# A change to a kernel

A Trainium2 kernel in raw Bass. Each change is traced through the code before it is run; then its result is given, and at the end why.

## The inputs

The reference program's inputs, by name, type and shape:

~~~text
x: float32 [32, 128, 1024]
ctx_4096: float32 [32, 128, 1024]
L0_xattn_Wq: float32 [128, 128]
L0_xattn_bq: float32 [128]
L0_xattn_Wk: float32 [128, 128]
L0_xattn_bk: float32 [128]
L0_xattn_Wv: float32 [128, 128]
L0_xattn_bv: float32 [128]
L0_xattn_Wo: float32 [128, 128]
L0_xattn_bo: float32 [128]
L0_xattn_gn_w: float32 [128]
L0_xattn_gn_b: float32 [128]
L1_xattn_Wq: float32 [1024, 1024]
L1_xattn_Aq: float32 [1024, 16]
L1_xattn_Bq: float32 [16, 1024]
L1_xattn_Wk: float32 [1024, 256]
L1_xattn_Ak: float32 [1024, 16]
L1_xattn_Bk: float32 [16, 256]
L1_xattn_Wv: float32 [1024, 256]
L1_xattn_Av: float32 [1024, 16]
L1_xattn_Bv: float32 [16, 256]
L1_xattn_Wo: float32 [1024, 1024]
L1_xattn_Ao: float32 [1024, 16]
L1_xattn_Bo: float32 [16, 1024]
~~~

## The kernel

This version passes the check below. Parts that the changes do not touch are left out, as marked.

~~~python
from contextlib import ExitStack
import concourse.bass as bass
from concourse import mybir
F32 = mybir.dt.float32
F32R = mybir.dt.float32r
BF16 = mybir.dt.bfloat16
ALU = mybir.AluOpType
ACT = mybir.ActivationFunctionType
AX_X = mybir.AxisListType.X
P = 128
BANK = 512
DMA = 16
def xattn_two_layers(nc, x, ctx_4096, Wq0, bq0, Wk0, bk0, Wv0, bv0, Wo0, bo0, gn_w, gn_b,
                     Wq, Aq, Bq, Wk, Ak, Bk, Wv, Av, Bv, Wo, Ao, Bo, out):
    B, E, L = x.shape
    HID = Wq.shape[1]
    KV = Wk.shape[1]
    R = Aq.shape[1]
    NC = HID // P
    HALF = HID // 2
    H0, D0 = 8, E // 8
    NH, HD = 32, HID // 32
    NKV = KV // HD
    GROUP = NH // NKV
    GQ = P // HD
    NQ = NKV // GQ
    HEADS = GQ * GROUP
    RING = 3
    HALVES = B * NQ
    GB = 4
    NG = B // GB
# ... lines 32 to 35 left out
    SCORE1 = float(HD) ** -0.5
# ... lines 37 to 39 left out
    with ExitStack() as ctx:
        end = nc.sbuf_usable_end
        start = (nc.sbuf_base + 63) // 64 * 64
        at = [start]
        def sb(name, shape, dt=F32):
            size = 4
            for n in shape[1:]:
                size *= n
            a = at[0]
            at[0] = a + (size + 31) // 32 * 32
            assert at[0] <= end, (name, at[0], end)
            return nc.alloc_sbuf_tensor_at(name, shape, dt, offset=a)
# ... lines 52 to 58 stand in the diff
        wo_dram = scratch("wo_dram", (PRODUCTS, P, 2, GROUP, BANK))
# ... lines 60 to 74 left out
        h_out = [sb(f"h_out{i}", [P, L]) for i in range(2)]
        kv_sb = [sb(f"kv_sb{i}", [P, 2 * KV]) for i in range(2)]
        kT_sb = [sb(f"kT_sb{i}", [P, NQ, 2, P], F32R) for i in range(2)]
        w_raw = [sb(f"w_raw{i}", [P, BANK]) for i in range(2)]
# ... lines 79 to 117 left out
        w_end, at[0] = at[0], at[0] - 4 * (NC * P + HID)
        w_raw += [sb(f"w_raw{i}", [P, BANK]) for i in (2, 3)]
        w_mix = sb("w_mix", [P, BANK])
        assert at[0] <= w_end
        at[0] = w_place
# ... lines 123 to 127 left out
        SCORE_ROWS, STACK_ROWS, LSE_ROWS = slice(0, 3 * HD), slice(0, 3 * HD + 2), slice(3 * HD, 3 * HD + 2)
        PIECE = 2 * GROUP * BANK * 4
        at[0] = shared
# ... lines 131 to 140 stand in the diff
        probT = sb("probT", [P, PROBS, BANK])
# ... lines 142 to 145 left out
        maxes = sb("maxes", [P, GB * GB * NQ, GQ, GROUP])
        sums = sb("sums", [P, GB * GB * NQ, GQ, GROUP])
        v_in = sb("v_in", [P, 2, GQ, HD])
        negs = sb("negs", [P, RING, GQ])
        at[0] = last_place
        lse_first = sb("lse_first", [P, GB, 2, P])
        at[0] = late_place
# ... lines 153 to 159 left out
        at[0] = hT_place + PIECE
        for m in range(2, 6):
# ... lines 162 to 167 stand in the diff
        def bank(i):
            return banks[i // 2][:, i % 2 * BANK:(i % 2 + 1) * BANK]
        def f32(ap):
            return ap.bitcast(F32)
        wqT0, wkT0, woT0 = (w0T[:, i, :] for i in range(3))
        S = {n: ctx.enter_context(nc.semaphore(n)) for n in (
            "const", "y_in0", "y_in1", "x_in0", "x_in1", "w_raw0", "w_raw1", "w_raw2", "w_raw3", "w0_in", "lora_in_kv", "lora_in_q", "lora_in_o",
            "wkv_in0", "wkv_in1", "lora_stack_kv", "lora_stack_q", "lora_stack_o", "lora_turn", "lora_hi", "lora_aT",
            "w0_turn", "bias_spread", "w0T", "bqk", "bq_scaled", "score_bias",
            "prep_mm", "prep_merged", "prep_hi", "wkv_lo_pool", "wkv_lo_dve", "prep_lo",
            "o_mix", "o_hi", "o_lo", "wo_out0", "wo_out1",
# ... lines 179 to 196 left out
        FIRST_Q, FIRST_O = NC, NC + 2 * NC
# ... lines 198 to 203 left out
        def raw_of(n):
            return (n - FIRST_Q) % 2 if n < FIRST_O else (n - FIRST_O) % 4
# ... lines 206 to 212 stand in the diff
            m, c, half = units[n]
# ... lines 214 to 216 left out
            hi, lo = (wq[:, half * GROUP:(half + 1) * GROUP, part, c, :].rearrange(
                "p j (g d) -> p g j d", g=GQ) for part in range(2))
# ... lines 219 to 231 stand in the diff
        piece_at = {(m, c): e for e, (m, c, _, _) in enumerate(PIECES)}
# ... lines 233 to 256 left out
        QUERY_SLOTS = 4 * NC * NG
        STEP = 16
        END = QUERY_SLOTS + STEP * PAIRS
# ... lines 260 to 266 stand in the diff
        SCORE_UNITS = HALVES * GROUP
        score_slot, score_at, log_slot, log_steps = {}, {}, {}, set()
        rest = 0
        for w in range(FIRST_SCORES, END):
            n = len(score_slot)
# ... lines 272 to 295 stand in the diff
            return log_at.get(w - after)
# ... lines 297 to 304 left out
        turn_at = {i - 4: i for i in range(4, 8)}
# ... lines 306 to 310 left out
        last_in = {}
# ... lines 312 to 320 stand in the diff
            where = 5 + n % 3 if n < EARLY_SCORES else 6 + n % 2
# ... lines 322 to 325 left out
        def out_bank(pair, m):
# ... lines 327 to 333 stand in the diff
            score_place[n] = n % 8 if score_slot[n] < FIRST_STACK_LAST else n % GROUP
# ... lines 335 to 339 left out
        def again_stack(k):
# ... lines 341 to 357 stand in the diff
            soonest = max(soonest, log_slot[chunk] + LOG_OUT + 1, again_slot(GQ * (k - 1) - 1) + 1 if k >= 2 else 0)
            again_load_at.setdefault(soonest, []).append(k)
        def score_column(k):
            return k % (GB * GB * NQ)
# ... lines 362 to 374 left out
        def tensor_program(pe):
# ... lines 376 to 488 left out
            def turn_h(i):
                b, half = divmod(i, 2)
                if turn_freed[i]:
                    pe.wait_ge(S["hT_lo"], turn_freed[i])
                elif turn_bank(i) == 3:
                    pe.wait_ge(S["gram_m"], B)
                    pe.wait_ge(S["gram_h"], B)
                else:
                    pe.wait_ge(S["kv"], B)
                pe.wait_ge(S[f"h_in{b % 2}"], DMA * (b // 2 + 1))
                for c in range(GROUP):
                    m = pe.transpose(bank(turn_bank(i))[:, c * P:(c + 1) * P],
                                     h_in[b % 2][:, (GROUP * half + c) * P:(GROUP * half + c + 1) * P], ident[:])
                m.then_inc(S["hT_mm"], 1)
            def project_first(w):
                both, quarter = divmod(w, 4)
# ... lines 505 to 512 stand in the diff
                        m = pe.matmul(bank(u)[:, 2 * both * P:2 * (both + 1) * P], wq[:, u, part, c, :], hT[1][:, both, of, c, :],
# ... lines 514 to 516 left out
            def project_q(w):
                u, quarter = divmod(w, 4)
                group, block = divmod(u, NC)
                if quarter == 0:
                    pe.wait_ge(S["hT_lo"], 8 * (group + 1))
# ... lines 522 to 529 left out
            def project_o(pair, m, part):
# ... lines 531 to 556 left out
                for c in (2 * part, 2 * part + 1):
                    for of, w in ((0, 0), (0, 1), (1, 0)):
                        mm = pe.matmul(out_bank(pair, m), op[m][:, of, c, :], wo[m][:, w, c, :],
                                       start=c == 0 and of == 0 and w == 0, stop=c == GROUP - 1 and of == 1)
# ... lines 561 to 587 stand in the diff
                    first = columns.start + i * GB * NQ
# ... lines 589 to 660 left out
            turn_k(B - 1)
# ... lines 662 to 667 stand in the diff
                    project_q(w)
                else:
# ... lines 670 to 676 stand in the diff
                if w == 1:
# ... lines 678 to 685 left out
        def scalar_program(act):
# ... lines 687 to 714 left out
                    act.wait_ge(S["prep_merged"], FIRST_O + 4 * c + tile + 1)
                act.copy(o_split[e % 2][:, 0, :], piece_tile(e)).then_inc(S["o_hi"], 1)
# ... lines 717 to 747 left out
            def softmax0(b):
                act.wait_ge(S["s_neg"], b + 1)
                act.activation(att[:], att[:], ACT.Exp, bias=att_stat[:, 1:2], scale=1.0,
                               accum_out=att_stat[:, 2:3]).then_inc(S["s_exp"], 1)
            def evacuate_n1(b):
                if b:
                    act.wait_ge(S["mix_mm"], b)
                act.wait_ge(S["n1_mm"], b + 1)
                act.copy(n1[:], small["n1", b][:, 0:P]).then_inc(S["n1"], 1)
            def write_h(b):
                if b >= 2:
                    act.wait_ge(S[f"h_out{b % 2}"], DMA * (b // 2))
                act.wait_ge(S["gbi"], b + 1)
# ... lines 761 to 772 stand in the diff
                for name in ("gram_mm", "kv_mm", "ysum", "x_hi", "x_lo"):
                    act.wait_ge(S[name], B - 1 if i < 4 else B)
                act.wait_ge(S["yT_mm"], 2 * (B - 1) if i < 4 else 2 * B)
# ... lines 776 to 791 stand in the diff
                act.activation(part, part, ACT.Ln).then_inc(S["ln"], 1)
            def probabilities(n):
# ... lines 794 to 797 left out
                if n >= PROBS:
                    act.wait_ge(S["pv_mm"], (n - PROBS) // GQ + 1)
# ... lines 800 to 828 left out
            for b in range(B):
                last = b == B - 1
# ... lines 831 to 833 left out
                if b and units_of(b - 1) and units_of(b - 1)[-1] < FIRST_O:
# ... lines 835 to 861 stand in the diff
                for n in units_of(b)[:-1]:
# ... lines 863 to 866 left out
            for w in range(END + 1):
# ... lines 868 to 874 left out
                if w - 1 in turn_at and turn_at[w - 1] < 8:
                    round_hT(turn_at[w - 1])
# ... lines 877 to 883 stand in the diff
                if w in score_at:
                    exponents(score_at[w])
        def vector_program(dve):
            def stack_lora(m):
                for half in range(2):
# ... lines 889 to 891 left out
                    dve.tensor_tensor(dst[32:64, :], ps[32:64, :], f32(dst[32:64, :]), ALU.subtract).then_inc(S["lora_aT"], 1)
# ... lines 893 to 972 left out
            def split_hT(i):
                hi, lo = hT_tile(i)
                if i >= 8:
                    b = i // 2
                    if i == 8:
                        dve.wait_ge(S["kv_mm"], B)
                    if b % GB == 0 and i % 2 == 0 and b >= 2 * GB:
                        dve.wait_ge(S["q_mm"], NC * (b // GB - 1))
                    dve.wait_ge(S["hT_mm"], i + 1)
                    dve.tensor_scalar(hi, turned(i), 1.0, None, ALU.mult).then_inc(S["hT_hi"], 1)
                dve.wait_ge(S["hT_hi"], i + 1)
                dve.tensor_tensor(lo, turned(i), f32(hi), ALU.subtract).then_inc(S["hT_lo"], 1)
            def rest_kT(b):
                dve.wait_ge(S["kT_hi"], b + 1)
# ... lines 987 to 1010 stand in the diff
                dve.wait_ge(S["max"], n + 1)
                dve.tensor_scalar(negs[:, n % RING, :], largest, -SCORE1, None, ALU.mult).then_inc(S["neg"], 1)
            def log_sums(chunk):
                part, top = (t[:, log_columns(chunk), :, :].rearrange("p h g j -> p (h g j)") for t in (sums, maxes))
                dve.wait_ge(S["max"], GROUP * GB * NQ * (LOG_GROUPS[chunk][-1] + 1))
                dve.wait_ge(S["ln"], chunk + 1)
# ... lines 1017 to 1030 stand in the diff
                dve.tensor_tensor(lo.bitcast(F32R), rows, hi, ALU.subtract).then_inc(S["lse_lo"], 1)
            def split_op(pair, m):
                tile, made = {0: (c_sb[:, 0, :], 0), 1: (c_sb[:, 1, :], 0), 2: (s2_sb[:], 2), 3: (c_sb[:, 2, :], 3),
                              4: (c_sb[:, 0, :], 1), 5: (c_sb[:, 1, :], 4), 6: (c_sb[:, 3, :], 0)}[m]
                if made:
                    dve.wait_ge(S["comb"], 4 * pair + made)
                else:
                    dve.wait_ge(S["c"], 4 * pair + {0: 1, 1: 2, 6: 4}[m])
# ... lines 1039 to 1048 stand in the diff
                dve.wait_ge(S["op_hi"], PRODUCTS * pair + m + 1)
                dve.tensor_tensor(op_part(m, 1), tile, f32(op_part(m, 0)), ALU.subtract).then_inc(S["op_lo"], 1)
            def combine(pair, which):
                a11, a12, a21, a22 = (c_sb[:, i, :] for i in range(4))
                if which == 1:
                    dve.wait_ge(S["c"], 4 * pair + 4)
                    dve.wait_ge(S["op_lo"], PRODUCTS * pair + 1)
# ... lines 1056 to 1063 stand in the diff
                    dve.tensor_tensor(s2_sb[:], a22, a11, ALU.subtract).then_inc(S["comb"], 1)
# ... lines 1065 to 1067 left out
                else:
                    dve.wait_ge(S["op_lo"], PRODUCTS * pair + 2)
                    dve.wait_ge(S["comb"], 4 * pair + 3)
                    dve.tensor_tensor(a12, a12, s2_sb[:], ALU.subtract).then_inc(S["comb"], 1)
# ... lines 1072 to 1143 left out
            for b in range(B):
# ... lines 1145 to 1158 left out
                rest_yT(b + 1, 1)
# ... lines 1160 to 1168 stand in the diff
                if b < 2:
# ... lines 1170 to 1224 left out
        def gpsimd_program(pool):
# ... lines 1226 to 1245 left out
            def prep_rest(n):
# ... lines 1247 to 1275 stand in the diff
                                   ALU.subtract).then_inc(S["o_lo"], 1)
            def power(b):
                pool.wait_ge(S["ve"], b + 1)
                pool.tensor_tensor(rstd, ve, minus_half[:], ALU.pow).then_inc(S["pow"], 1)
            def stack_lora(m):
# ... lines 1281 to 1288 left out
                pool.tensor_tensor(lora_b[m][64:96, :], lora_b3[m][64:96, :], f32(lora_b[m][64:96, :]),
                                   ALU.subtract).then_inc(stack, 1)
# ... lines 1291 to 1293 left out
            for b in range(B):
                pool.wait_ge(S["x_hi"], b + 1)
                pool.tensor_tensor(x_lo[:], x_in[b % 2][:], f32(x_hi[:]), ALU.subtract).then_inc(S["x_lo"], 1)
                if b and units_of(b - 1) and units_of(b - 1)[-1] < FIRST_O:
# ... lines 1298 to 1320 stand in the diff
            pool.memset(k_stack[LSE_ROWS, :, :, :].bitcast(F32), -1.0).then_inc(S["stack_ones"], 1)
        def sync_program(sp):
            def load_lora_a(m):
                for a, first, b, col in factors[m]:
                    if m == "o":
                        rows = a.rearrange("(q g j d) r -> q g d j r", q=NQ, g=GQ, j=GROUP)
# ... lines 1327 to 1353 left out
            def load_raw(n):
                if n >= N_UNITS:
                    return
                m, c, half = units[n]
                of = slice(half * BANK, (half + 1) * BANK)
                i = raw_of(n)
                if FIRST_Q + 2 <= n < FIRST_O + 2:
                    sp.wait_ge(S["prep_lo"], n - 2 - FIRST_Q + 1)
                elif FIRST_O + 2 <= n < FIRST_O + 4:
                    sp.wait_ge(S["lora_stack_o"], 5)
                    sp.wait_ge(S["lora_aT"], LORA_AT["o"] + 2)
                elif n >= FIRST_O + 4:
                    before = (n - FIRST_O) // 4 - 1
                    sp.wait_ge(S["o_mix"], 4 * before + (1, 2, 3, 4)[i])
                    sp.wait_ge(S["o_lo"], piece_at[(0, 4, 5, 1)[i], before] + 1)
                if m == "q":
# ... lines 1370 to 1377 stand in the diff
            def write_pieces(i):
                for e in MADE[i]:
                    m, c, _, _ = PIECES[e]
                    sp.wait_ge(S["o_lo"], e + 1)
                    sp.dma_start(wo_dram[m, :, :, c, :], f32(o_split[e % 2][:])).then_inc(S[f"wo_out{e % 2}"], DMA)
            def finish_blocks(i):
                write_pieces(i)
# ... lines 1385 to 1392 stand in the diff
            def write_kv(b):
# ... lines 1394 to 1441 stand in the diff
                group, of = divmod(k, GB * NQ)
                chunk = [group in groups for groups in LOG_GROUPS].index(True)
                if k >= 2:
                    sp.wait_ge(S["st_mm"], GQ * (k - 1))
                else:
                    sp.wait_ge(S["sc_mm"], TWO_STACKS)
# ... lines 1448 to 1455 stand in the diff
                                 S[f"again_in{k % 2}"], DMA)
                if k >= 2:
                    sp.wait_ge(S["pv_mm"], k - 1)
                sp.dma_start(v_in[:, k % 2, :, :], v_dram[b][:, q * P:(q + 1) * P].rearrange(
# ... lines 1460 to 1466 stand in the diff
            WO_LOADS = {LAST_TURN + 1: (0, NC * (NG - 1)), LAST_TURN + 3: (1, NC * (NG - 1)), LAST_TURN + 9: (2, NC * NG - 6),
# ... lines 1468 to 1474 left out
            def load_block(pair, i):
                if pair >= PAIRS:
                    return
# ... lines 1478 to 1489 stand in the diff
                sp.wait_ge(S["o"], READS * pair + BLOCK_DONE[i])
                sp.dma_start(out[b][:, of], h_blk[i][:]).then_inc(S[f"out{i}"], DMA)
# ... lines 1492 to 1514 left out
            for b in range(B):
                load_y(b + 2)
                load_x(b + 1)
                if b == B - 3:
                    sp.wait_ge(S["prep_mm"], FIRST_O)
# ... lines 1520 to 1523 left out
                if b == 4:
                    load_raw(FIRST_O + 2)
# ... lines 1526 to 1539 stand in the diff
                if w == 4:
# ... lines 1541 to 1543 left out
                if w - 2 in turn_at and turn_at[w - 2] % 2 and turn_at[w - 2] >= 8:
                    b = turn_at[w - 2] // 2 + 2
# ... lines 1546 to 1557 stand in the diff
                for k in score_keys_at.get(w, ()):
# ... lines 1559 to 1561 left out
                for k in again_load_at.get(w, ()):
# ... lines 1563 to 1569 stand in the diff
                    load_block(0, 2)
# ... lines 1571 to 1611 left out
def kernel(**inputs):
# ... lines 1613 to 1617 left out
    for name in _INS:
        a = np.ascontiguousarray(inputs[name])
        arrays[f"in_{name}"] = a
        args.append(nc.dram_tensor(f"in_{name}", a.shape, mybir.dt.from_np(a.dtype), kind="ExternalInput").ap())
# ... lines 1622 to 1626 left out
~~~

## The check

Each version is built for the chip and then run in the instruction-level simulator with its race detector on. The run must end, and the outputs must be finite and agree with the reference within bounds. A version can fail by a data race, a semaphore race, a deadlock, NaN or inf, wrong values, a read of memory that it has not written, or a refusal by the build. The simulator fills memory that was never written with NaN and refuses most reads of bytes that still belong to an earlier tile. The race detector takes semaphore waits and drains, with what follows from them, as order. Queue order serves between TensorE's matmuls and transposes, except in the row-tile case below; on another engine it does not order a compute instruction's write after an earlier compute instruction's read, whatever the distance. It also counts as data races, when nothing orders them, two engines on one PSUM bank and 32-partition quadrant, reads included; two matmuls from different row tiles of one tiling mode into one bank and quadrant; and two Pool instructions in which different Q7 cores both read or both write the same 16 partitions, the cores being counted from each operand's start partition. A wait on an engine's compute instruction covers its earlier compute instructions. Most reads of SBUF or PSUM bytes last written under another tensor's name are refused, padding included.

## Change 1, to the kernel above

~~~diff
--- before.py
+++ after.py
@@ -52,7 +52,7 @@
         def scratch(name, shape, dt=F32):
             return nc.dram_tensor(name, shape, dt, kind="Internal").ap()
         h_dram = scratch("h_dram", (B, P, HID))
-        k_dram = scratch("k_dram", (HALVES, P, 3, P))
+        k_dram = scratch("k_dram", (HALVES, 3 * HD, GQ, P))
         q_dram = scratch("q_dram", (HALVES, P, 3, GROUP * P))
         lse_dram = scratch("lse_dram", (NG, P, 2, P))
         v_dram = scratch("v_dram", (B, P, KV))
@@ -131,10 +131,7 @@
         hT_place = at[0]
         hT = [sb(f"hT{i}", [P, 2, 2, NC, 2 * P], F32R) for i in range(2)]
         q_place = at[0]
-        q_part = [sb(f"q_part{i}", [P, 2, BANK], F32R) for i in range(2)]
-        s2_sb = sb("s2_sb", [P, BANK])
-        h_blk = [sb(f"h_blk{i}", [P, BANK]) for i in range(2)]
-        lse_rows = sb("lse_rows", [P, 2, 2, P])
+        q_part = [sb(f"q_part{i}", [P, 2, GB, 2, P], F32R) for i in range(2)]
         q_stack = [sb(f"q_stack{i}", [3 * HD + 2, GQ, GROUP, P], F32R) for i in range(RING)]
         k_stack = sb("k_stack", [3 * HD + 2, 4, GQ, P], F32R)
         PROBS = 5
@@ -162,6 +159,10 @@
             op[m] = sb(f"op{m}", [P, 2, GROUP, P], F32R)
         assert at[0] == hT_place + 2 * PIECE
         at[0] = q_place
+        s2_sb = sb("s2_sb", [P, BANK])
+        h_blk = [sb(f"h_blk{i}", [P, BANK]) for i in range(2)]
+        lse_rows = sb("lse_rows", [P, 1, 2, P])
+        at[0] = q_place + 4 * 2 * GB * 2 * P
         op[6] = sb("op6", [P, 2, GROUP, P], F32R)
         h_blk += [sb(f"h_blk{i}", [P, BANK]) for i in (2, 3)]
         banks = [ctx.enter_context(nc.psum_tensor(f"bank{i}", [P, 2 * BANK], F32)) for i in range(4)]
@@ -206,7 +207,7 @@
         def raw_in(n):
             if n < FIRST_O:
                 return DMA * ((n - FIRST_Q) // 2 + 1)
-            return (DMA * NC if raw_of(n) < 2 else 0) + DMA * GQ * ((n - FIRST_O) // 4 + 1)
+            return (DMA * NC if raw_of(n) < 2 else 0) + DMA * ((n - FIRST_O) // 4 + 1)
         def raw_piece(n):
             return wkv_raw[:, units[n][1], :] if n < FIRST_Q else w_raw[raw_of(n)][:]
         def prep_parts(n):
@@ -219,13 +220,11 @@
             return raw.rearrange("p (g j d) -> p g j d", g=GQ, j=GROUP), hi, lo
         PIECES = []
         MADE = {}
-        for i in range(4 * GROUP + 1):
+        for i in range(4 * GROUP + 2):
             c, member = divmod(i, 4)
-            made = {0: [(0, c, 0, 0)], 1: [(3, c, 4, 4 * c + 1)], 2: [(5, c, 2, 0), (4, c, 1, 4 * c + 2)],
-                    3: [(1, c, 3, 0), (2, c, 4, 4 * c + 3)]}[member]
-            made = made if c < GROUP else []
-            if member == 0 and c:
-                made = made + [(6, c - 1, 4, 4 * c)]
+            made = {0: [(2, c - 1, 4, 4 * c - 1), (0, c, 0, 0)], 1: [(6, c - 1, 4, 4 * c)],
+                    2: [(3, c, 4, 4 * c + 1), (5, c, 2, 0)], 3: [(4, c, 1, 4 * c + 2), (1, c, 3, 0)]}[member]
+            made = [piece for piece in made if 0 <= piece[1] < GROUP]
             MADE[i] = range(len(PIECES), len(PIECES) + len(made))
             PIECES += made
         N_PIECES = len(PIECES)
@@ -260,7 +259,7 @@
         PRODUCT_SLOTS = {i: (m, part) for m, both in enumerate(((0, 1), (2, 3), (4, 5), (7, 8), (9, 10), (11, 12), (13, 15)))
                          for part, i in enumerate(both)}
         AHEAD = 19
-        FIRST_SCORES, LAST_TURN = 40, QUERY_SLOTS - 4 * NC
+        FIRST_SCORES, LAST_TURN, LAST_EARLY = 24, QUERY_SLOTS - 4 * NC, QUERY_SLOTS - AHEAD - 5
         def step_of(w):
             return divmod(w - QUERY_SLOTS, STEP)
         LOG_GROUPS = ((0, 1, 2, 3), (4, 5), (6,), (7,))
@@ -272,24 +271,24 @@
             pair, i = step_of(w)
             chunk = len(log_slot)
             if chunk < len(LOG_GROUPS) and n >= GB * NQ * GROUP * (LOG_GROUPS[chunk][-1] + 1):
-                if chunk == 0:
+                if w < QUERY_SLOTS:
                     log_slot[chunk] = w
-                    rest = w + 8
+                    rest = w + (4 if chunk else 8)
                 elif i == 0:
                     log_slot[chunk] = w + 7
                     log_steps.add(pair)
             if n == SCORE_UNITS or w < rest:
                 continue
-            if w < LAST_TURN:
-                take = w % 16 != 15 and (n % GROUP or w < LAST_TURN - 5)
+            if w < LAST_EARLY:
+                take = True
             elif w < QUERY_SLOTS:
-                take = w % 2 == 0
+                take = w % 4 == 0
             else:
-                take = i in range(9 if pair in log_steps else 1, STEP, 2)
+                take = i % 3 == 1 and (i > 9 or pair not in log_steps)
             if take:
                 score_slot[n] = w
                 score_at[w] = n
-        assert len(score_slot) == SCORE_UNITS and len(log_slot) == len(LOG_GROUPS)
+        assert log_slot[1] < QUERY_SLOTS - AHEAD and len(score_slot) == SCORE_UNITS and len(log_slot) == len(LOG_GROUPS)
         log_at = {w: chunk for chunk, w in log_slot.items()}
         LOG_ADD, LOG_TURN, LOG_ROWS, LOG_OUT = 2, 5, 6, 7
         def log_chunk(w, after):
@@ -312,9 +311,13 @@
         for i in range(2 * B):
             turn_freed[i] = last_in.get(turn_bank(i), -1) + 1
             last_in[turn_bank(i)] = i
+        def score_half(n):
+            group, of = divmod(n // GQ, GB * NQ)
+            q, b = divmod(of, GB)
+            return NQ * (GB * group + b) + q
         def score_bank(n):
-            return bank(5 + n % 3 if score_slot[n] < LAST_TURN else 6 + n % 2)
-        EARLY_SCORES = sum(w < LAST_TURN for w in score_slot.values())
+            return bank(5 + n % 3 if score_slot[n] < LAST_EARLY else 6 + n % 2)
+        EARLY_SCORES = sum(w < LAST_EARLY for w in score_slot.values())
         score_freed = {}
         last_in = {}
         for n in range(SCORE_UNITS):
@@ -327,7 +330,7 @@
             return bank(2 if m in (0, 4) else (m in (2, 5)) ^ (pair % 2))
         READS = 11
         BLOCK_DONE = (2, 10, 8, 11)
-        FIRST_STACK_LAST = LAST_TURN - 8
+        FIRST_STACK_LAST = LAST_EARLY - 4
         score_place, place_freed = {}, {}
         last_in = {}
         for n in range(SCORE_UNITS):
@@ -341,17 +344,16 @@
             return q_stack[1 + k % 2]
         def queries_out(k):
             b, q = divmod(k, NQ)
-            return NC * (b // GB) + GROUP * q + GROUP - 1
+            return (NC * (b // GB) + GROUP * q + GROUP) // 2 - 1
         score_load_at, score_keys_at, again_load_at = {}, {}, {}
         soonest = 0
         for n in range(SCORE_UNITS):
-            k, member = divmod(n, GROUP)
-            soonest = max(soonest, 4 * queries_out(k) + 6)
+            soonest = max(soonest, 8 * queries_out(score_half(n)) + 10)
             if place_freed[n]:
                 soonest = max(soonest, score_slot[place_freed[n] - 1] + 1)
             score_load_at.setdefault(soonest, []).append(n)
-            if member == 0:
-                score_keys_at.setdefault(max(soonest, score_slot[n - 5] + 1) if n >= 8 else soonest, []).append(k)
+            if n % GQ == 0:
+                score_keys_at.setdefault(max(soonest, score_slot[n - 5] + 1) if n >= 8 else soonest, []).append(n // GQ)
         soonest = score_slot[TWO_STACKS - 1] + 1
         for k in range(HALVES):
             chunk = [k // (GB * NQ) in groups for groups in LOG_GROUPS].index(True)
@@ -505,8 +507,8 @@
                 if w == 0:
                     pe.wait_ge(S["yT_lo"], 2 * B)
                     pe.wait_ge(S["prep_lo"], 2 * NC)
-                if quarter == 0:
-                    pe.wait_ge(S["hT_lo"], 4 * (both + 1))
+                if quarter < 2:
+                    pe.wait_ge(S["hT_lo"], 4 * both + 3 + quarter)
                 u = quarter // 2
                 for c in range(quarter % 2 * GROUP, quarter % 2 * GROUP + GROUP):
                     for part, of in ((0, 0), (1, 0), (0, 1)):
@@ -561,27 +563,29 @@
                 if part == 1:
                     mm.then_inc(S["o_mm"], 1)
             def scores(n):
-                k, member = divmod(n, GROUP)
+                k, g = divmod(n, GQ)
                 place = score_place[n]
                 if n == 0:
                     pe.wait_ge(S["h"], B)
                     pe.wait_ge(S["kT"], B)
                     pe.wait_ge(S["ve"], B)
-                if member == 0:
+                if g == 0:
                     pe.wait_ge(S[f"score_keys{k % 2}"], DMA * (k // 2 + 1))
                 pe.wait_ge(S[f"score_in{place}"], place_in(n))
                 if score_freed[n]:
                     pe.wait_ge(S["exp"], GQ * score_freed[n])
-                for g in range(GQ):
-                    m = pe.matmul(score_bank(n)[:, g * P:(g + 1) * P], q_stack[place // GROUP][SCORE_ROWS, g, member, :],
+                for j in range(GROUP):
+                    m = pe.matmul(score_bank(n)[:, j * P:(j + 1) * P], q_stack[place // GQ][SCORE_ROWS, g, j, :],
                                   k_stack[SCORE_ROWS, k % 2, g, :], start=True, stop=True)
                 m.then_inc(S["sc_mm"], 1)
             def turn_log(chunk):
                 before = sum(len(groups) for groups in LOG_GROUPS[:chunk])
                 columns = log_columns(chunk)
                 pe.wait_ge(S["lse"], chunk + 1)
-                if chunk:
+                if chunk >= 2:
                     pe.wait_ge(S["c"], sum(w <= log_slot[chunk] + LOG_TURN for w in context_at))
+                elif chunk:
+                    pe.wait_ge(S["lse_lo"], chunk)
                 else:
                     pe.wait_ge(S["hT_lo"], turn_freed[8])
                 for i in range(len(LOG_GROUPS[chunk])):
@@ -662,6 +666,8 @@
             for w in range(END):
                 if w in score_at:
                     scores(score_at[w])
+                if w < 4:
+                    turn_h(turn_at[w])
                 if w < 8:
                     project_first(w)
                 elif w < QUERY_SLOTS:
@@ -670,7 +676,7 @@
                     pair, i = step_of(w)
                     if i in PRODUCT_SLOTS:
                         project_o(pair, *PRODUCT_SLOTS[i])
-                if w in turn_at:
+                if w >= 4 and w in turn_at:
                     turn_h(turn_at[w])
                 if w == 0:
                     mean_product(B - 1)
@@ -761,12 +767,12 @@
                 act.activation(h_out[b % 2][:], banks[2][:], ACT.Identity, bias=gbi, scale=gsc).then_inc(S["h"], 1)
             def evacuate_kv(b):
                 if b >= 2:
-                    act.wait_ge(S[f"kv_out{b % 2}"], 3 * DMA * (b // 2))
+                    act.wait_ge(S[f"kv_out{b % 2}"], 7 * DMA * (b // 2))
                 act.wait_ge(S["kv_mm"], b + 1)
                 act.copy(kv_sb[b % 2][:], bank(2)).then_inc(S["kv"], 1)
             def evacuate_kT(b):
                 if b >= 2:
-                    act.wait_ge(S[f"kv_out{b % 2}"], 3 * DMA * (b // 2))
+                    act.wait_ge(S[f"kv_out{b % 2}"], 7 * DMA * (b // 2))
                 act.wait_ge(S["kT_mm"], b + 1)
                 act.copy(kT_sb[b % 2][:, :, 0, :], small["kT", b][:, 0:KV].rearrange("p (q t) -> p q t", q=NQ)).then_inc(S["kT_hi"], 1)
             def round_hT(i):
@@ -776,16 +782,16 @@
                 act.wait_ge(S["hT_mm"], i + 1)
                 act.copy(hT_tile(i)[0], turned(i)).then_inc(S["hT_hi"], 1)
             def exponents(n):
-                k, member = divmod(n, GROUP)
+                k, g = score_half(n), n % GQ
                 if n == 0:
                     act.wait_ge(S["o_lo"], N_PIECES)
-                if score_column(k) == 0 and member == 0 and k:
+                if n == GB * GB * NQ * GQ:
                     act.wait_ge(S["lse"], 1)
                 act.wait_ge(S["neg"], n + 1)
-                for g in range(GQ):
-                    part = score_bank(n)[:, g * P:(g + 1) * P]
-                    act.activation(part, part, ACT.Exp, bias=negs[:, n % RING, g:g + 1], scale=SCORE1,
-                                   accum_out=sums[:, score_column(k), g, member:member + 1]).then_inc(S["exp"], 1)
+                for j in range(GROUP):
+                    part = score_bank(n)[:, j * P:(j + 1) * P]
+                    act.activation(part, part, ACT.Exp, bias=negs[:, n % RING, j:j + 1], scale=SCORE1,
+                                   accum_out=sums[:, score_column(k), g, j:j + 1]).then_inc(S["exp"], 1)
             def logarithms(chunk):
                 part = sums[:, log_columns(chunk), :, :].rearrange("p h g j -> p (h g j)")
                 act.wait_ge(S["exp"], GQ * GROUP * GB * NQ * (LOG_GROUPS[chunk][-1] + 1))
@@ -835,27 +841,27 @@
                     prep_round(units_of(b - 1)[-1])
                 made = MADE[b - NC * 2 - 1] if b > 2 * NC else ()
                 for e in made:
-                    if not PIECES[e][3]:
+                    if PIECES[e][3]:
                         out_round(e)
                 round_yT(b + 1, 0)
                 softmax0(b)
+                if last:
+                    round_hT(0)
                 if b:
                     write_h(b - 1)
                 round_yT(b + 1, 1)
+                evacuate_n1(b)
                 if last:
-                    round_hT(0)
-                evacuate_n1(b)
+                    round_hT(1)
                 round_mix(b)
                 if last:
-                    round_hT(1)
+                    round_hT(2)
                 evacuate_kv(b)
-                if last:
-                    round_hT(2)
                 if b:
                     evacuate_kT(b - 1)
                 sum_y(b + 1)
                 for e in made:
-                    if PIECES[e][3]:
+                    if not PIECES[e][3]:
                         out_round(e)
                 if b < 2:
                     stack_lora("qo"[b])
@@ -877,7 +883,7 @@
                 if w == 3:
                     write_h(B - 1)
                 if 5 <= w < 8:
-                    for e in (MADE[4 * GROUP - 1][0:1], MADE[4 * GROUP - 1][1:2], MADE[4 * GROUP])[w - 5]:
+                    for e in MADE[4 * GROUP + w - 6]:
                         out_round(e)
                 if w in log_at:
                     logarithms(log_at[w])
@@ -987,24 +993,29 @@
                 dve.tensor_tensor(kT_sb[b % 2][:, :, 1, :], small["kT", b][:, 0:KV].rearrange("p (q t) -> p q t", q=NQ),
                                   f32(kT_sb[b % 2][:, :, 0, :]), ALU.subtract).then_inc(S["kT"], 1)
             def split_q(u):
-                hi, lo = (q_part[u % 2][:, part, :] for part in range(2))
+                pair, of = divmod(u, 2)
+                hi, lo = (q_part[pair % 2][:, part, :, of, :] for part in range(2))
+                made = bank(u % 2).rearrange("p (b n) -> p b n", b=GB)
                 if u == 0:
                     dve.wait_ge(S["mx_mm"], B)
-                if u >= 2:
-                    dve.wait_ge(S[f"q_out{u % 2}"], 3 * DMA * (u // 2))
+                if u == 2:
+                    for i in range(2):
+                        dve.wait_ge(S[f"h_out{i}"], DMA * B // 2)
+                if pair >= 2 and of == 0:
+                    dve.wait_ge(S[f"q_out{pair % 2}"], 3 * DMA * (pair // 2))
                 dve.wait_ge(S["q_mm"], u + 1)
-                dve.tensor_scalar(hi, bank(u % 2), 1.0, None, ALU.mult).then_inc(S["q_hi"], 1)
+                dve.tensor_scalar(hi, made, 1.0, None, ALU.mult).then_inc(S["q_hi"], 1)
                 dve.wait_ge(S["q_hi"], u + 1)
-                dve.tensor_tensor(lo, bank(u % 2), f32(hi), ALU.subtract).then_inc(S["q_lo"], 1)
+                dve.tensor_tensor(lo, made, f32(hi), ALU.subtract).then_inc(S["q_lo"], 1)
             def maxima(n):
-                k, member = divmod(n, GROUP)
-                largest = maxes[:, score_column(k), :, member]
+                k, g = score_half(n), n % GQ
+                largest = maxes[:, score_column(k), g, :]
                 if n == 0:
                     dve.wait_ge(S["o_lo"], N_PIECES)
-                if score_column(k) == 0 and member == 0 and k:
+                if n == GB * GB * NQ * GQ:
                     dve.wait_ge(S["lse_mm"], 1)
                 dve.wait_ge(S["sc_mm"], n + 1)
-                dve.tensor_reduce(largest, score_bank(n).rearrange("p (g t) -> p g t", g=GQ), AX_X,
+                dve.tensor_reduce(largest, score_bank(n).rearrange("p (j t) -> p j t", j=GROUP), AX_X,
                                   ALU.max).then_inc(S["max"], 1)
                 if n >= RING:
                     dve.wait_ge(S["exp"], GQ * (n - RING + 1))
@@ -1017,14 +1028,13 @@
                 dve.scalar_tensor_tensor(top, part, 1.0 / SCORE1, top, ALU.mult, ALU.add).then_inc(S["lse"], 1)
             def log_split(chunk):
                 groups = len(LOG_GROUPS[chunk])
-                tile = lse_rows if chunk else lse_first
+                tile = lse_rows if chunk >= 2 else lse_first
                 hi, lo = (tile[:, 0:groups, part, :] for part in range(2))
                 rows = bank(3)[:, 0:groups * P].rearrange("p (a n) -> p a n", a=groups)
-                if chunk >= 2:
+                if chunk % 2:
                     dve.wait_ge(S[f"lse_out{chunk - 1}"], DMA)
-                if chunk == 1:
-                    for i in range(2):
-                        dve.wait_ge(S[f"h_out{i}"], DMA * B // 2)
+                elif chunk:
+                    dve.wait_ge(S["q_out0"], 3 * DMA * NC * NG // 4)
                 dve.wait_ge(S["lse_mm"], chunk + 1)
                 dve.tensor_scalar(hi.bitcast(F32R), rows, 1.0, None, ALU.mult).then_inc(S["lse_hi"], 1)
                 dve.wait_ge(S["lse_hi"], chunk + 1)
@@ -1039,10 +1049,9 @@
                 if pair:
                     dve.wait_ge(S["o_mm"], PRODUCTS * (pair - 1) + m + 1)
                 elif m == 1:
-                    dve.wait_ge(S["lse_out0"], DMA)
+                    dve.wait_ge(S["lse_out1"], DMA)
                 elif m == 6:
-                    for i in range(2):
-                        dve.wait_ge(S[f"q_out{i}"], 3 * DMA * NC * NG // 2)
+                    dve.wait_ge(S["q_out1"], 3 * DMA * NC * NG // 4)
                 elif m:
                     dve.wait_ge(S["q_mm"], NC * NG)
                 dve.tensor_scalar(op_part(m, 0), tile, 1.0, None, ALU.mult).then_inc(S["op_hi"], 1)
@@ -1056,8 +1065,7 @@
                     dve.tensor_tensor(a11, a11, a21, ALU.subtract).then_inc(S["comb"], 1)
                 elif which == 2:
                     if pair == 0:
-                        for i in range(2):
-                            dve.wait_ge(S[f"h_out{i}"], DMA * B // 2)
+                        dve.wait_ge(S["q_out0"], 3 * DMA * NC * NG // 4)
                     else:
                         dve.wait_ge(S["o"], READS * (pair - 1) + 9)
                     dve.wait_ge(S["comb"], 4 * pair + 1)
@@ -1160,9 +1168,10 @@
                 last = b == B - 1
                 if last:
                     split_hT(0)
+                if last:
+                    split_hT(1)
                 split_mix(b)
                 if last:
-                    split_hT(1)
                     split_hT(2)
                 if b:
                     rest_kT(b - 1)
@@ -1247,29 +1256,28 @@
                 raw, hi, lo = prep_parts(n)
                 pool.wait_ge(S["prep_hi"], n + 1)
                 pool.tensor_tensor(lo, raw, f32(hi), ALU.subtract).then_inc(S["wkv_lo_pool" if n < FIRST_Q else "prep_lo"], 1)
-            def out_mix(e):
-                m, c, tile, mixed = PIECES[e]
-                if m == 3:
+            def out_mix(i):
+                c, member = divmod(i, 4)
+                if member == 1 and c < GROUP:
                     if c:
                         pool.wait_ge(S["o_hi"], piece_at[6, c - 1] + 1)
                         pool.wait_ge(S["o_lo"], piece_at[6, c - 1] + 1)
                     pool.wait_ge(S["prep_merged"], FIRST_O + 4 * c + 2)
-                    made = pool.tensor_tensor(w_mix[:], w_raw[1][:], w_raw[0][:], ALU.subtract)
-                elif m == 4:
+                    pool.tensor_tensor(w_mix[:], w_raw[1][:], w_raw[0][:], ALU.subtract).then_inc(S["o_mix"], 1)
+                elif member == 2:
                     pool.wait_ge(S["prep_merged"], FIRST_O + 4 * c + 3)
-                    pool.wait_ge(S["o_mix"], mixed - 1)
-                    made = pool.tensor_tensor(w_raw[1][:], w_raw[2][:], w_raw[1][:], ALU.subtract)
-                elif m == 2:
+                    pool.wait_ge(S["o_mix"], 4 * c + 1)
+                    pool.tensor_tensor(w_raw[1][:], w_raw[2][:], w_raw[1][:], ALU.subtract).then_inc(S["o_mix"], 1)
+                elif member == 3:
                     pool.wait_ge(S["o_hi"], piece_at[3, c] + 1)
                     pool.wait_ge(S["o_lo"], piece_at[3, c] + 1)
-                    pool.wait_ge(S["o_mix"], mixed - 1)
-                    made = pool.tensor_tensor(w_mix[:], w_raw[2][:], w_mix[:], ALU.subtract)
-                else:
-                    pool.wait_ge(S["o_hi"], piece_at[2, c] + 1)
-                    pool.wait_ge(S["o_lo"], piece_at[2, c] + 1)
-                    pool.wait_ge(S["prep_merged"], FIRST_O + 4 * c + 4)
-                    made = pool.tensor_tensor(w_mix[:], w_raw[3][:], w_mix[:], ALU.subtract)
-                made.then_inc(S["o_mix"], 1)
+                    pool.wait_ge(S["o_mix"], 4 * c + 2)
+                    pool.tensor_tensor(w_mix[:], w_raw[2][:], w_mix[:], ALU.subtract).then_inc(S["o_mix"], 1)
+                elif member == 0 and c:
+                    pool.wait_ge(S["o_hi"], piece_at[2, c - 1] + 1)
+                    pool.wait_ge(S["o_lo"], piece_at[2, c - 1] + 1)
+                    pool.wait_ge(S["prep_merged"], FIRST_O + 4 * c)
+                    pool.tensor_tensor(w_mix[:], w_raw[3][:], w_mix[:], ALU.subtract).then_inc(S["o_mix"], 1)
             def out_rest(e):
                 pool.wait_ge(S["o_hi"], e + 1)
                 pool.tensor_tensor(o_split[e % 2][:, 1, :], piece_tile(e), f32(o_split[e % 2][:, 0, :]),
@@ -1298,23 +1306,23 @@
                     prep_rest(units_of(b - 1)[-1])
                 made = MADE[b - NC * 2 - 1] if b > 2 * NC else ()
                 for e in made:
+                    if PIECES[e][3]:
+                        out_rest(e)
+                if b:
+                    power(b - 1)
+                if b > 2 * NC:
+                    out_mix(b - NC * 2 - 1)
+                for e in made:
                     if not PIECES[e][3]:
-                        out_rest(e)
-                if b:
-                    power(b - 1)
-                for e in made:
-                    if PIECES[e][3]:
-                        out_mix(e)
                         out_rest(e)
                 if b < 2:
                     stack_lora("qo"[b])
                 for n in units_of(b)[:-1]:
                     prep_rest(n)
             power(B - 1)
-            for i in (4 * GROUP - 1, 4 * GROUP):
+            for i in (4 * GROUP - 1, 4 * GROUP, 4 * GROUP + 1):
+                out_mix(i)
                 for e in MADE[i]:
-                    if PIECES[e][3]:
-                        out_mix(e)
                     out_rest(e)
             pool.wait_ge(S["prep_mm"], N_UNITS)
             pool.wait_ge(S["o_lo"], N_PIECES)
@@ -1370,8 +1378,7 @@
                     sp.dma_start(w_raw[i][:], Wq[c * P:(c + 1) * P, of]).then_inc(S[f"w_raw{i}"], DMA)
                 else:
                     rows = Wo.rearrange("(q g j d) n -> q j g d n", q=NQ, g=GQ, j=GROUP)[c // GROUP, c % GROUP]
-                    for g in range(GQ):
-                        sp.dma_start(w_raw[i][g * HD:(g + 1) * HD, :], rows[g, :, of]).then_inc(S[f"w_raw{i}"], DMA)
+                    sp.dma_start(w_raw[i][:], rows[:, :, of]).then_inc(S[f"w_raw{i}"], DMA)
             def finish_unit(n):
                 if n + 2 < FIRST_O + 2:
                     load_raw(n + 2)
@@ -1385,8 +1392,11 @@
                 c, member = divmod(i, 4)
                 if member == 0 and c:
                     load_raw(FIRST_O + 4 * c + 3)
-                elif member:
-                    load_raw(FIRST_O + 4 * (c + 1) + member - 1)
+                elif member == 1:
+                    load_raw(FIRST_O + 4 * (c + 1))
+                elif member == 3:
+                    load_raw(FIRST_O + 4 * (c + 1) + 1)
+                    load_raw(FIRST_O + 4 * (c + 1) + 2)
             def write_h(b):
                 sp.wait_ge(S["h"], b + 1)
                 sp.dma_start(h_dram[b], h_out[b % 2][:]).then_inc(S[f"h_out{b % 2}"], DMA)
@@ -1394,48 +1404,49 @@
                 sp.wait_ge(S["kv"], b + 1)
                 sp.wait_ge(S["kT"], b + 1)
                 sp.dma_start(v_dram[b], kv_sb[b % 2][:, KV:2 * KV]).then_inc(S[f"kv_out{b % 2}"], DMA)
-                keys = k_dram[NQ * b:NQ * (b + 1)].rearrange("q p a t -> p q a t")
-                sp.dma_start(keys[:, :, 0, :], f32(kT_sb[b % 2][:, :, 0, :])).then_inc(S[f"kv_out{b % 2}"], DMA)
-                sp.dma_start(keys[:, :, 1:3, :].rearrange("p q a t -> p q (a t)"),
-                             f32(kT_sb[b % 2][:]).rearrange("p q a t -> p q (a t)")).then_inc(S[f"kv_out{b % 2}"], DMA)
+                for q in range(NQ):
+                    rows = k_dram[NQ * b + q].rearrange("(d a) g t -> a g d t", a=3)
+                    for row, part in ((0, 0), (1, 0), (2, 1)):
+                        sp.dma_start(rows[row], f32(kT_sb[b % 2][:, q, part, :])).then_inc(S[f"kv_out{b % 2}"], DMA)
             def load_h(b):
                 sp.wait_ge(S[f"h_out{b % 2}"], DMA * (b // 2 + 1))
                 if b >= 2:
                     sp.wait_ge(S["hT_mm"], 2 * (b - 1))
                 sp.dma_start(h_in[b % 2][:], h_dram[b]).then_inc(S[f"h_in{b % 2}"], DMA)
-            def put_q(u):
-                group, block = divmod(u, NC)
-                q, j = divmod(block, GROUP)
-                halves = q_dram.rearrange("(b q) p a n -> q p a b n", q=NQ)[q, :, :, GB * group:GB * (group + 1), j * P:(j + 1) * P]
-                sp.wait_ge(S["q_lo"], u + 1)
+            def put_q(pair):
+                group, of = divmod(pair, NC // 2)
+                q, j = divmod(2 * of, GROUP)
+                halves = q_dram.rearrange("(b q) p a n -> q p a b n", q=NQ)[
+                    q, :, :, GB * group:GB * (group + 1), j * P:(j + 2) * P]
+                sp.wait_ge(S["q_lo"], 2 * pair + 2)
                 for row, part in ((0, 0), (1, 1), (2, 0)):
-                    sp.dma_start(halves[:, row, :, :], f32(q_part[u % 2][:, part, :]).rearrange(
-                        "p (b n) -> p b n", b=GB)).then_inc(S[f"q_out{u % 2}"], DMA)
+                    sp.dma_start(halves[:, row, :, :], f32(q_part[pair % 2][:, part, :, :, :]).rearrange(
+                        "p b j n -> p b (j n)")).then_inc(S[f"q_out{pair % 2}"], DMA)
             def wait_queries(k):
                 last = queries_out(k)
-                for u in (last - 1, last):
-                    sp.wait_ge(S[f"q_out{u % 2}"], 3 * DMA * (u // 2 + 1))
-            def load_score_keys(k):
-                if k == 0:
+                for pair in (last - 1, last):
+                    sp.wait_ge(S[f"q_out{pair % 2}"], 3 * DMA * (pair // 2 + 1))
+            def load_score_keys(i):
+                if i == 0:
                     sp.wait_ge(S["prep_mm"], N_UNITS)
-                    for i in range(2):
-                        sp.wait_ge(S[f"kv_out{i}"], 3 * DMA * B // 2)
-                if k >= 2:
-                    sp.wait_ge(S["sc_mm"], GROUP * (k - 1))
-                sp.dma_start(f32(k_stack[SCORE_ROWS, k % 2, :, :]),
-                             k_dram[k].rearrange("(g d) a t -> (d a) g t", g=GQ)).then_inc(S[f"score_keys{k % 2}"], DMA)
+                    for e in range(2):
+                        sp.wait_ge(S[f"kv_out{e}"], 7 * DMA * B // 2)
+                if i >= 2:
+                    sp.wait_ge(S["sc_mm"], GQ * (i - 1))
+                sp.dma_start(f32(k_stack[SCORE_ROWS, i % 2, :, :]),
+                             k_dram[score_half(GQ * i)]).then_inc(S[f"score_keys{i % 2}"], DMA)
             def load_queries(n):
-                k, member = divmod(n, GROUP)
+                k, g = score_half(n), n % GQ
                 if n == 0:
                     for i in range(2):
                         sp.wait_ge(S[f"wo_out{i}"], DMA * ((N_PIECES + 1 - i) // 2))
                     sp.wait_ge(S["ysum"], B)
                 if place_freed[n]:
                     sp.wait_ge(S["sc_mm"], place_freed[n])
-                if member == 0:
+                if g == 0:
                     wait_queries(k)
-                sp.dma_start(f32(q_stack[score_place[n] // GROUP][SCORE_ROWS, :, member, :]),
-                             q_dram[k, :, :, member * P:(member + 1) * P].rearrange("(g d) a n -> (d a) g n", g=GQ)).then_inc(
+                sp.dma_start(f32(q_stack[score_place[n] // GQ][SCORE_ROWS, g, :, :]).rearrange("r j n -> r (j n)"),
+                             q_dram[k, g * HD:(g + 1) * HD].rearrange("d a n -> (d a) n")).then_inc(
                                  S[f"score_in{score_place[n]}"], DMA)
             def load_again(k):
                 b, q = divmod(k, NQ)
@@ -1448,8 +1459,7 @@
                 wait_queries(k)
                 sp.dma_start(f32(again_stack(k)[SCORE_ROWS, :, :, :]).rearrange("r g j n -> r g (j n)"),
                              q_dram[k].rearrange("(g d) a n -> (d a) g n", g=GQ)).then_inc(S[f"again_in{k % 2}"], DMA)
-                sp.dma_start(f32(k_stack[SCORE_ROWS, 2 + k % 2, :, :]),
-                             k_dram[k].rearrange("(g d) a t -> (d a) g t", g=GQ)).then_inc(S[f"again_in{k % 2}"], DMA)
+                sp.dma_start(f32(k_stack[SCORE_ROWS, 2 + k % 2, :, :]), k_dram[k]).then_inc(S[f"again_in{k % 2}"], DMA)
                 sp.wait_ge(S[f"lse_out{chunk}"], DMA)
                 sp.dma_start(f32(again_stack(k)[LSE_ROWS, :, :, :]).rearrange("a g j n -> a (g j) n"),
                              lse_dram[group, of * HEADS:(of + 1) * HEADS].rearrange("r a n -> a r n")).then_inc(
@@ -1460,7 +1470,7 @@
                     "p (g d) -> p g d", g=GQ)).then_inc(S[f"v_in{k % 2}"], DMA)
             def put_log(chunk):
                 groups = LOG_GROUPS[chunk]
-                tile = lse_rows if chunk else lse_first
+                tile = lse_rows if chunk >= 2 else lse_first
                 sp.wait_ge(S["lse_lo"], chunk + 1)
                 sp.dma_start(lse_dram[groups[0]:groups[-1] + 1].rearrange("e p a n -> p e a n"),
                              tile[:, 0:len(groups), :, :]).then_inc(S[f"lse_out{chunk}"], DMA)
@@ -1478,12 +1488,8 @@
                 b, of = block_of(pair, i)
                 if pair:
                     sp.wait_ge(S[f"out{i}"], DMA * pair)
-                elif i < 2:
-                    for e in range(2):
-                        sp.wait_ge(S[f"h_out{e}"], DMA * B // 2)
                 else:
-                    for e in range(2):
-                        sp.wait_ge(S[f"q_out{e}"], 3 * DMA * NC * NG // 2)
+                    sp.wait_ge(S[f"q_out{i // 2}"], 3 * DMA * NC * NG // 4)
                 sp.dma_start(h_blk[i][:], h_dram[b][:, of]).then_inc(S[f"h_blk{i}"], DMA)
             def write_block(pair, i):
                 b, of = block_of(pair, i)
@@ -1526,14 +1532,15 @@
                     load_raw(FIRST_O + 3)
                 if b:
                     write_h(b - 1)
+                if b == B - 1:
+                    load_h(2)
                 if b > 2 * NC:
                     finish_blocks(b - 2 * NC - 1)
                 if b:
                     write_kv(b - 1)
                 for n in units_of(b)[:-1]:
                     finish_unit(n)
-            for b in range(2, GB):
-                load_h(b)
+            load_h(3)
             write_kv(B - 1)
             for w in range(END + 2):
                 pair, i = step_of(w)
@@ -1546,12 +1553,10 @@
                     if b < B:
                         load_h(b)
                 if w == 8:
-                    for made in (4 * GROUP - 1, 4 * GROUP):
+                    for made in (4 * GROUP - 1, 4 * GROUP, 4 * GROUP + 1):
                         write_pieces(made)
-                if w == 7:
-                    put_q(0)
-                if 9 <= w <= QUERY_SLOTS + 1 and w % 4 == 1:
-                    put_q(w // 4 - 1)
+                if 9 <= w <= QUERY_SLOTS + 1 and w % 8 == 1:
+                    put_q(w // 8 - 1)
                 chunk = log_chunk(w, LOG_OUT)
                 if chunk is not None:
                     put_log(chunk)
@@ -1563,7 +1568,7 @@
                     load_again(k)
                 if w in WO_LOADS:
                     load_wo(*WO_LOADS[w])
-                if w == QUERY_SLOTS - 4:
+                if w == QUERY_SLOTS - 2:
                     load_block(0, 0)
                     load_block(0, 1)
                 if w == QUERY_SLOTS + 3:
~~~

### Trace

1. The hunks, in order.
- `k_dram` becomes (HALVES, 3*HD, GQ, P).
- `q_part` grows to [P,2,GB,2,P]; `s2_sb`, `h_blk0/1` and `lse_rows` (now one group) move onto `q_part0`, and op6 and `h_blk2/3` onto `q_part1`.
- `raw_in` counts one DMA per Wo piece.
- `PIECES`/`MADE` are regrouped into 4*GROUP+2 steps.
- The score schedule, `score_half`, score banks and query bookkeeping (pairs of blocks) change.
- Tensor program: `project_first` waits, `scores`, `turn_log` and the position of `turn_h` change.
- Scalar program: `kv_out` counts of 7, `exponents`, and the order of `round_hT`/`out_round` change.
- Vector program: `split_q`, `maxima`, `log_split`, `split_op` and `combine` waits, and the order of `split_hT`.
- Pool program: `out_mix` takes a step i instead of a piece e, and runs at new places.
- Sync program: Wo loads, `finish_blocks`, `write_kv`, `put_q`, key and query loads, `load_h(2)`, `load_block`.

2. Sizes. STACK rows 3*HD+2 and `bank(2)` = 2*KV fit HD=32, GQ=4, KV=256, NQ=2, GROUP=4, NC=8. The tail of steps starting at 15 after `MADE[b - NC * 2 - 1]` gives B=32, NG=8, HALVES=64, QUERY_SLOTS=256.

3. Layout. `q_part` is 2*4*2*128*4 = 8192 B each, 16384 in all. The old tiles were 8192+2048+4096+2048 = 16384, so the region has not grown. The overlay on `q_part0` is 2048+4096+1024 = 7168; on `q_part1` it is 4096+4096 = 8192. Both fit. `op6` and `h_blk2` wait for `q_out1`; `s2_sb` and `h_blk0` wait for `q_out0`, at 3*16*16 = 768, which is 16 pairs of three DMAs. The old `h_out` wait moves to `if u == 2`, the first write of `q_part1`.

4. Query pairs. `put_q(pair)` runs at w=8*pair+9: w=9 is pair 0, w=257 is pair 31. `queries_out` gives 4*group+1 for q=0 and 4*group+3 for q=1, and `soonest` is 8*that+10, one slot after the put. Can a later pair's increments satisfy `wait_queries`? No: the pair after next is written only behind `dve.wait_ge(S[f"q_out{pair % 2}"], 3 * DMA * (pair // 2))`.

5. Score schedule. Units go out from w=24, one a slot; n=128 is reached at w=152, so `log_slot[0]`=152 and rest=160. n=192 is reached at w=224, so `log_slot[1]`=224, below 256-19=237: the assert holds. Units 192 to 195 take slots 228 to 231; `FIRST_STACK_LAST`=228 sends them to places n%4. `score_half` permutes only inside a group of eight halves, so column reuse at n == 128 still matches group 4.

6. Keys. The DRAM rows are (d a), with hi, hi, lo from `((0, 0), (1, 0), (2, 1))`, as the old planes held. Seven DMAs a batch match `7 * DMA`. The destination view `rows[row]` is [4,32,128] against a [128,128] source, and `w_raw[i][:]` faces [4,32,512]. Element counts agree; whether the builder accepts the unequal shapes is not visible in the printed lines and carries no verdict here.

7. `project_first`: quarter 0 reads c 0..3 of two batches, that is tiles 4*both and 4*both+2, covered by 4*both+3. Quarter 1 adds tiles 4*both+1 and 4*both+3, covered by 4*both+4. This is in order.

8. `round_hT(2)` now precedes `evacuate_kv(31)`. Does `turn_h(2)` wait for `kv` at 32? That depends on `turn_bank`, whose lines are left out, so this stays open.

9. Pieces. MADE by step: 0 has (0,0); 1 is empty; 2 has (3,0),(5,0); 3 has (4,0),(1,0). Each later c contributes (2,c-1),(0,c); (6,c-1); (3,c),(5,c); (4,c),(1,c). That is 5+3*7 = 26 pieces, e=0..25, through step 15. Step 16 is c=4, member 0: (0,4) is filtered out and (2,3) remains, e=26. Step 17 has (6,3), e=27. N_PIECES is 28.

10. `out_mix` inside the batch loop. At b=21, i=4: the first loop runs `out_rest` for the mixed piece (2,0), then `out_mix(4)` waits `S["o_lo"], piece_at[2, c - 1] + 1` for that same piece, already issued ahead of it on Pool. At i=1, 2 and 3 the awaited pieces, if any, belong to earlier steps. At i=14 (b=31), member 2 waits on `prep_merged` and on `o_mix` 13, set at i=13. The loop order is consistent.

11. The tail of the Pool program has another order: `for i in (4 * GROUP - 1, 4 * GROUP, 4 * GROUP + 1):` runs `out_mix(i)` first, then `out_rest(e)` for each e in `MADE[i]`. For i=15, member 3 and c=3, the wait is on piece (3,3), which is in MADE[14] and already made. It forms the new `w_mix`, `o_mix` reaches 15, and pieces 24 and 25 follow; `o_lo` can reach 26.

12. For i=16, member 0 and c=4: `elif member == 0 and c:` is taken. It executes `pool.wait_ge(S["o_lo"], piece_at[2, c - 1] + 1)` with piece_at[2,3]=26, so it needs `o_lo` ≥ 27. Who raises `o_lo` to 27? Only `out_rest(26)` carries `.then_inc(S["o_lo"], 1)` for piece 26, and Pool issues it after this `out_mix(16)`. Could the preceding `o_hi` wait be the only real one? ACT can raise `o_hi` to 27 through `out_round(26)`, but that does not touch `o_lo`. Pool therefore waits for its own later instruction. The Trainium skill states that the GpSimdE queue is strict FIFO, so nothing behind the wait can pass it.

13. Does anything make that wait vacuous? `o_lo` counts one per piece, from `out_rest` only, so its value at the wait is at most 26. The result does not rest on GROUP=4 either: 4*GROUP is always member 0 with c=GROUP, and piece (2, GROUP-1) always lies in that step.

14. Consequences: Sync's `write_pieces(16)` waits `o_lo` 27, and ACT's and DVE's first scores wait `o_lo` at N_PIECES=28. All engines stop.

15. Ranking. The open points of steps 6 and 8 rest on unseen lines. The Pool self-wait in the tail is certain on every schedule and comes before any score is evaluated. The forecast is a hang: Pool stuck at `o_lo` ≥ 27 with the semaphore at 26.

Verdict before the run: it deadlocks (chance of passing: 3 in 100).

### Result

The version deadlocked.

~~~text
DeadlockException: Deadlock detected!
simulate(): machine quiescent with 38 timeline(s) still parked — deadlock:
  core 0 I-10844: parked on SemWait { wait: SyncWait { sync_type: semaphore, id: 133, ant_name: Some("o_mix"), wait_mode: sem_ge_imm, wait_value: Some(16), wait_reg: None }, receive_overhead_ns: 8 }
  core 0 I-15077: parked on SemWait { wait: SyncWait { sync_type: semaphore, id: 198, ant_name: Some("q_out0"), wait_mode: sem_ge_imm, wait_value: Some(48), wait_reg: None }, receive_overhead_ns: 11 }
  core 0 I-18516: parked on SemWait { wait: SyncWait { sync_type: semaphore, id: 135, ant_name: Some("o_lo"), wait_mode: sem_ge_imm, wait_value: Some(27), wait_reg: None }, receive_overhead_ns: 8 }
  core 0 I-19250: parked on SemWait { wait: SyncWait { sync_type: semaphore, id: 135, ant_name: Some("o_lo"), wait_mode: sem_ge_imm, wait_value: Some(27), wait_reg: None }, receive_overhead_ns: 0 }
  core 0 I-3410: parked on SemWait { wait: SyncWait { sync_type: semaphore, id: 190, ant_name: Some("h_in0"), wait_mode: sem_ge_imm, wait_value: Some(64), wait_reg: None }, receive_overhead_ns: 29 }
[cut]
~~~

## Trying a fix

Step 12 found it: both `o_lo` ≥ 27 waits are `out_mix(16)` on Pool and, by the code, Sync's `write_pieces(16)`; `o_mix` ≥ 16 is ACT before piece 27. The list is cut. Pool's tail must issue `out_rest(26)` before `out_mix(16)`, as its batch loop does.

~~~diff
--- before.py
+++ after.py
@@ -1322,7 +1322,7 @@
             power(B - 1)
             for i in (4 * GROUP - 1, 4 * GROUP, 4 * GROUP + 1):
-                out_mix(i)
                 for e in MADE[i]:
                     out_rest(e)
+                out_mix(i)
             pool.wait_ge(S["prep_mm"], N_UNITS)
             pool.wait_ge(S["o_lo"], N_PIECES)
~~~

Pieces 24 and 25 need only `o_mix` 14; then `out_mix(15)` raises it to 15, piece 26 brings `o_lo` to 27, `out_mix(16)` gives `o_mix` 16, and piece 27 ends the count at 28. `out_mix(17)` does nothing. No count or space changes. The risk lies in what the hang hid: scores, log chunks and overlays on `q_part` had not run, and the left-out bank choices may still hide a race. Chance of passing: 70 in 100.

The patched version passed the check.

The run confirms that the tail order was the fault (not run on a chip). The patch cures it and keeps the regrouping, but also puts `out_mix(15)` behind `out_rest(24)` and `out_rest(25)`, though it waits only for piece (3,3) and `o_mix` 14. "Pieces 24 and 25 need only `o_mix` 14" holds of the mix counts alone: `(1, c, 3, 0)` takes no mix itself, and both pieces also wait for `o_hi`. Placing `o_mix` 16 at ACT rests on left-out lines. No hunk is proven alone.

## Why change 1 failed

The deciding rule is that a wait in an in-order queue cannot be met by an increment issued behind it on the same queue. The wait and the increment stand in the Pool code; the strict FIFO GpSimdE queue is from the Trainium skill. Before the change the tail mixed and finished piece by piece, so `out_rest` of piece (2,3) preceded the mix for (6,3). A chip would hang too (not run).

The trace in hindsight. Steps 9 to 13 decided it, and their counts hold. Step 14 names the waits at 28 in the first scores; the values in the message point to earlier stops, likely ACT on its way to piece 27 and DVE in `split_q(4)`. The open shapes in step 6 are settled for the build, and the `kv` order in step 8, which rested on left-out lines, for the simulator, by the patched version, which passed with the same lines.

To carry over. When work is regrouped into steps that both finish an old piece and mix a new one over its buffer, check the order in the loop and again in its separately written tail. A wait in an in-order queue must not need an increment issued later on that queue.
